# A change to a kernel

A Trainium2 kernel in raw Bass. Each change is traced through the code before it is run; then its result is given, and at the end why.

## The inputs

The reference program's inputs, by name, type and shape:

~~~text
r_dense_features: float32 [2048, 128]
ids: int32 [2048, 26]
tbl_0: float32 [1000, 128]
tbl_1: float32 [1000, 128]
tbl_2: float32 [1000, 128]
tbl_3: float32 [1000, 128]
tbl_4: float32 [1250, 128]
tbl_5: float32 [1250, 128]
tbl_6: float32 [125000, 128]
tbl_7: float32 [1000, 128]
tbl_8: float32 [1000, 128]
tbl_9: float32 [1000, 128]
tbl_10: float32 [1250, 128]
tbl_11: float32 [12500, 128]
tbl_12: float32 [1000, 128]
tbl_13: float32 [1000, 128]
tbl_14: float32 [1250, 128]
tbl_15: float32 [12500, 128]
tbl_16: float32 [1250, 128]
tbl_17: float32 [1000, 128]
tbl_18: float32 [1250, 128]
tbl_19: float32 [1000, 128]
tbl_20: float32 [1250, 128]
tbl_21: float32 [12500, 128]
tbl_22: float32 [1250, 128]
tbl_23: float32 [1000, 128]
tbl_24: float32 [1000, 128]
tbl_25: float32 [12500, 128]
W_top1: float32 [607, 512]
b_top1: float32 [512]
W_top2: float32 [512, 256]
b_top2: float32 [256]
W_top3: float32 [256, 1]
~~~

## The kernel

This version passes the check below.

~~~python
import concourse.bass as bass
from concourse import mybir
from contextlib import ExitStack
P = 128
D = 128
BATCH = 2048
TILES = BATCH // P
TURNS = TILES // 2
SPAN = 2 * P
TABLES = 26
SLOTS = TABLES + 1
LOOKUP_TABLES = [0, 1, 2, 3, 7, 8, 9]
LOOKUPS = len(LOOKUP_TABLES)
LOOKUP_ROWS = 1000
BLOCK = 125
BLOCKS = LOOKUP_ROWS // BLOCK
COUPLES = -(-LOOKUPS // 2)
HOTS = 4
HOT_WAIT = [LOOKUPS - max(u for u in range(LOOKUPS) if u % HOTS == t) for t in range(HOTS)]
HOT_WAIT = [w + t for t, w in enumerate(HOT_WAIT)] + [HOTS] * (LOOKUPS - HOTS)
GATHER_TABLES = [t for t in range(TABLES) if t not in LOOKUP_TABLES]
GATHERS = len(GATHER_TABLES)
ROW_SLOTS = 1 + GATHERS
PACK = 4
PACKS = -(-ROW_SLOTS // PACK)
QUADS = 4
GROUPS = P // QUADS
HALF = GROUPS // 2
GRAM_COLS = SLOTS - 1
COLS = 7
TERMS = COLS + 1
HIDDEN1, HIDDEN2 = 512, 256
CHUNKS1, CHUNKS2 = HIDDEN1 // P, HIDDEN2 // P
STEPS = CHUNKS1 + CHUNKS2 + 1
WIDTH = BLOCKS * D
IN_VECT = SPAN * SLOTS // WIDTH
W_PLACES = 3
ITEMS = LOOKUPS + TERMS
assert LOOKUPS - IN_VECT == 1 and WIDTH == 2 * HIDDEN1
T_PACKS = [[2, 3], [2, 3, 4]]
BANK_ORDER = ([("lookup", t) for t in range(HOTS)] + [("pack", 0, k) for k in T_PACKS[0]]
              + [("lookup", t) for t in range(HOTS, LOOKUPS)] + [("pack", 1, k) for k in T_PACKS[1]])
assert len(BANK_ORDER) % 2 == 0 and COUPLES % 2 == 0
def build(nc, dense, ids, lookup_ids, gather_tables, lookup_tables, w_terms, b1, w2, b2, w3, out):
    fp32, f32r, i32 = mybir.dt.float32, mybir.dt.float32r, mybir.dt.int32
    ACT = mybir.ActivationFunctionType
    ALU = mybir.AluOpType
    with ExitStack() as ctx:
        def sbuf(name, shape, dtype=fp32):
            return ctx.enter_context(nc.sbuf_tensor(name, shape, dtype))
        def psum(name, shape):
            return ctx.enter_context(nc.psum_tensor(name, shape, fp32))
        def sem(name):
            return ctx.enter_context(nc.semaphore(name))
        idx = [sbuf(f"idx{b}", [P, TABLES], i32) for b in range(2)]
        rows = [sbuf(f"rows{b}", [P, ROW_SLOTS, D]) for b in range(2)]
        vecT = sbuf("vecT", [P, SPAN, SLOTS])
        terms_high = sbuf("terms_high", [P, TERMS, SPAN], f32r)
        terms_low = sbuf("terms_low", [P, TERMS, SPAN], f32r)
        h2 = sbuf("h2", [P, CHUNKS2, SPAN])
        y = sbuf("y", [1, SPAN])
        w1_high = sbuf("w1_high", [P, TERMS, HIDDEN1], f32r)
        w1_low = sbuf("w1_low", [P, TERMS, HIDDEN1], f32r)
        w_dense = sbuf("w_dense", [P, HIDDEN1])
        w2s = sbuf("w2s", [P, CHUNKS1, HIDDEN2])
        w3s = sbuf("w3s", [P, CHUNKS2])
        b1s = sbuf("b1s", [P, CHUNKS1])
        b2s = sbuf("b2s", [P, CHUNKS2])
        ident = sbuf("ident", [P, P])
        table_high = [sbuf(f"table_high{t}", [BLOCK, BLOCKS, D], f32r) for t in range(LOOKUPS)]
        table_low = [sbuf(f"table_low{t}", [BLOCK, BLOCKS, D], f32r) for t in range(LOOKUPS)]
        onehot = [sbuf(f"onehot{n}", [BLOCK, BLOCKS, SPAN], f32r) for n in range(HOTS)]
        row_number = sbuf("row_number", [P, BLOCKS])
        lids = sbuf("lids", [LOOKUPS, SPAN], i32)
        lidf = sbuf("lidf", [LOOKUPS, SPAN], f32r)
        pick = sbuf("pick", [LOOKUPS, LOOKUPS, P], f32r)
        terms = sbuf("terms", [P, TERMS, P])
        h1 = sbuf("h1", [P, CHUNKS1, SPAN])
        psT = [psum(f"psT{n}", [P, 512]) for n in range(2)]
        psI = [psum(f"psI{n}", [P, 512]) for n in range(2)]
        psG = [psum(f"psG{n}", [P, 512]) for n in range(2)]
        psM = [psum(f"psM{n}", [P, 512]) for n in range(2)]
        idx_in = [sem(f"idx_in{b}") for b in range(2)]
        dense_in = [sem(f"dense_in{b}") for b in range(2)]
        gathered = [sem(f"gathered{b}") for b in range(2)]
        gathering = sem("gathering")
        constants_in = sem("constants_in")
        lids_in = sem("lids_in")
        lids_taken = sem("lids_taken")
        item_in = [sem(f"item_in{n}") for n in range(ITEMS)]
        ident_zeroed = sem("ident_zeroed")
        ident_ready = sem("ident_ready")
        row_number_ready = sem("row_number_ready")
        pick_ready = sem("pick_ready")
        w_dense_ready = sem("w_dense_ready")
        item_high = sem("item_high")
        item_low = sem("item_low")
        terms_zeroed = sem("terms_zeroed")
        ids_spread = sem("ids_spread")
        onehot_ready = sem("onehot_ready")
        looked_up = sem("looked_up")
        lookup_moved = sem("lookup_moved")
        pack_ready = sem("pack_ready")
        packs_moved = [sem("even_packs_moved"), sem("odd_packs_moved")]
        gram_ready = sem("gram_ready")
        gram_moved = sem("gram_moved")
        terms_high_ready = sem("terms_high_ready")
        terms_low_ready = sem("terms_low_ready")
        mlp_ready = sem("mlp_ready")
        mlp_moved = sem("mlp_moved")
        y_stored = sem("y_stored")
        block = ctx.enter_context(nc.Block())
        def bank(*use):
            if use in BANK_ORDER:
                return psT[BANK_ORDER.index(use) % 2]
            return psG[use[2] % 2]
        def pack_slots(k):
            return min(PACK, ROW_SLOTS - k * PACK)
        def item(n):
            flat = "p j n -> p (j n)"
            if n < LOOKUPS:
                if n < IN_VECT:
                    raw = vecT[0:BLOCK, :, :].rearrange("p s v -> p (s v)")[:, n * WIDTH:(n + 1) * WIDTH]
                else:
                    raw = h1[0:BLOCK, :, :].rearrange(flat)
                return raw, table_high[n][:, :, :].rearrange(flat), table_low[n][:, :, :].rearrange(flat)
            w = n - LOOKUPS
            return w_dense[:, :] if w == COLS else w_place(w), w1_high[:, w, :], w1_low[:, w, :]
        def w_place(w):
            half = CHUNKS1 // 2
            place = [h1[:, 0:half, :], h1[:, half:CHUNKS1, :], h2[:, :, :]][w % W_PLACES]
            return place.rearrange("p j n -> p (j n)")
        @block.sync
        def _(sp):
            def load_idx(turn, b):
                sp.dma_start(idx[b][:, :], ids[bass.ds(turn * SPAN + b * P, P), :]).then_inc(idx_in[b], 16)
            def load_dense(turn, b):
                sp.dma_start(rows[b][:, 0, :], dense[bass.ds(turn * SPAN + b * P, P), :]).then_inc(dense_in[b], 16)
            def load_lids(turn):
                sp.dma_start(lids[:, :], lookup_ids[:, bass.ds(turn * SPAN, SPAN)]).then_inc(lids_in, 16)
            load_idx(0, 0)
            load_lids(0)
            load_idx(0, 1)
            load_dense(0, 0)
            load_dense(0, 1)
            for n in range(ITEMS):
                if n < LOOKUPS:
                    src = lookup_tables[n].rearrange("(k p) d -> p k d", p=BLOCK)
                    sp.dma_start(item(n)[0].rearrange("p (k d) -> p k d", k=BLOCKS), src).then_inc(item_in[n], 16)
                else:
                    w = n - LOOKUPS
                    if w == COLS:
                        sp.dma_start(w_dense[:, :], w_terms[:, w, :]).then_inc(item_in[n], 16)
                        w += 1
                    if w != W_PLACES - 1:
                        sp.wait_ge(item_low, LOOKUPS + max(0, w - W_PLACES + 1))
                    sp.dma_start(w_place(w), w_terms[:, w, :]).then_inc(item_in[n], 16)
                if n == LOOKUPS - 1:
                    sp.wait_ge(lids_taken, 1)
                    load_lids(1)
                    sp.wait_ge(gathered[0], 16 * GATHERS)
                    load_idx(1, 0)
            def loads(turn, more, first=False):
                for b in range(2):
                    if not (b == 0 and first):
                        sp.wait_ge(gathered[b], turn * (16 * GATHERS))
                        load_idx(turn, b)
                    sp.wait_ge(pack_ready, turn * (2 * PACKS) - (1 - b) * PACKS)
                    load_dense(turn, b)
                    if b == 0 and more:
                        sp.wait_ge(lids_taken, turn + 1)
                        load_lids(turn + 1)
            loads(1, True, True)
            with sp.Fori(2, TURNS - 1) as turn:
                loads(turn, True)
            loads(TURNS - 1, False)
        @block.gpsimd
        def _(pool):
            def gather(b):
                for s, t in enumerate(gather_tables):
                    f = GATHER_TABLES[s]
                    pool.indirect_dma_start(
                        out=rows[b][:, 1 + s, :], out_offset=None, in_=t,
                        in_offset=bass.IndirectOffsetOnAxis(ap=idx[b][:, f:f + 1], axis=0),
                    ).then_inc(gathered[b], 16)
            pool.memset(ident[:, :], 0.0).then_inc(ident_zeroed, 1)
            pool.iota(row_number[:, :], pattern=[[BLOCK, BLOCKS]], base=0, channel_multiplier=1,
                      allow_small_or_imprecise_dtypes=True).then_inc(row_number_ready, 1)
            pool.memset(terms[:, :, :], 0.0).then_inc(terms_zeroed, 1)
            pool.wait_ge(ident_zeroed, 1)
            pool.affine_select(out=ident[:, :], in_=ident[:, :], compare_op=ALU.not_equal, fill=1.0,
                               base=0, pattern=[[-1, P]], channel_multiplier=1).then_inc(ident_ready, 1)
            pool.wait_ge(idx_in[0], 16)
            gather(0)
            pool.wait_ge(idx_in[1], 16)
            gather(1)
            with pool.Fori(1, TURNS) as turn:
                for b in range(2):
                    pool.wait_ge(idx_in[b], turn * 16 + 16)
                    pool.wait_ge(pack_ready, turn * (2 * PACKS) - (1 - b) * PACKS)
                    pool.sem_inc(gathering, 1)
                    gather(b)
        @block.tensor
        def _(pe):
            def spread_ids(turn, q, first=False):
                if q >= 2:
                    pe.wait_ge(onehot_ready, turn * LOOKUPS + 2 * (q - 1))
                elif not first:
                    pe.wait_ge(onehot_ready, turn * LOOKUPS - (LOOKUPS - 2 * (COUPLES - 1) if q == 0 else 0))
                for n in range(min(2, LOOKUPS - 2 * q)):
                    last = pe.matmul(psI[q % 2][:, n * SPAN:(n + 1) * SPAN], pick[:, 2 * q + n, :],
                                     lidf[:, :], start=True, stop=True)
                last.then_inc(ids_spread, 1)
            def wait_packs(turn, b, n):
                odd = (n - 1) % 2
                each = PACKS // 2 if odd else -(-PACKS // 2)
                pe.wait_ge(packs_moved[odd], turn * (2 * each) + b * each + (n + 1) // 2)
            def bank_empty(turn, *use, first=False):
                if use not in BANK_ORDER:
                    b, k = use[1:]
                    if k >= PACK:
                        wait_packs(turn, b, k - PACK + 1)
                    elif b == 1 or not first:
                        pe.wait_ge(gram_moved, turn * 4 + 2 * b - 1 + k % 2)
                    return
                at = BANK_ORDER.index(use) - 2
                if at >= 0:
                    before = BANK_ORDER[at]
                    if before[0] == "lookup":
                        pe.wait_ge(lookup_moved, turn * LOOKUPS + before[1] + 1)
                    else:
                        wait_packs(turn, before[1], before[2] + 1)
            def look_up(turn, t, first=False):
                bank_empty(turn, "lookup", t)
                if first:
                    pe.wait_ge(item_low, t + 1)
                pe.wait_ge(onehot_ready, turn * LOOKUPS + t + 1)
                o = bank("lookup", t)[:, 0:SPAN]
                for k in range(BLOCKS):
                    hot = onehot[t % HOTS][:, k, :]
                    pe.matmul(o, table_high[t][:, k, :], hot, start=k == 0, stop=False)
                    last = pe.matmul(o, table_low[t][:, k, :], hot, start=False, stop=k == BLOCKS - 1)
                last.then_inc(looked_up, 1)
            def transpose(turn, b, first=False):
                pe.wait_ge(gathered[b], turn * (16 * GATHERS) + 16 * GATHERS)
                pe.wait_ge(dense_in[b], turn * 16 + 16)
                for k in range(PACKS):
                    bank_empty(turn, "pack", b, k, first=first)
                    for s in range(pack_slots(k)):
                        last = pe.transpose(bank("pack", b, k)[:, s * P:(s + 1) * P],
                                            rows[b][:, k * PACK + s, :], ident[:, :])
                    last.then_inc(pack_ready, 1)
            def gram(turn, b, half):
                if half == 0:
                    wait_packs(turn, b, PACKS - 1)
                    wait_packs(turn, b, PACKS)
                    pe.wait_ge(lookup_moved, turn * LOOKUPS + LOOKUPS)
                for g in range(HALF):
                    for s in range(QUADS):
                        at = b * P + GROUPS * s + HALF * half + g
                        last = pe.matmul(
                            psG[half][32 * s:32 * s + SLOTS, g * GRAM_COLS:(g + 1) * GRAM_COLS],
                            vecT[:, at, :], vecT[:, at, 1:SLOTS], start=True, stop=True)
                last.then_inc(gram_ready, 1)
            def layer1(m, c):
                if c == 0:
                    pe.wait_ge(terms_high_ready, m * 2 + 2)
                if c >= 2:
                    pe.wait_ge(mlp_moved, m * STEPS + c - 1)
                w = slice(c * P, (c + 1) * P)
                o = psM[c % 2][:, 0:SPAN]
                for j in range(TERMS):
                    pe.matmul(o, w1_high[:, j, w], terms_high[:, j, :], start=j == 0, stop=False)
                    pe.matmul(o, w1_low[:, j, w], terms_high[:, j, :], start=False, stop=False)
                if c == 0:
                    pe.wait_ge(terms_low_ready, m * 2 + 2)
                for j in range(TERMS):
                    last = pe.matmul(o, w1_high[:, j, w], terms_low[:, j, :], start=False, stop=j == TERMS - 1)
                last.then_inc(mlp_ready, 1)
            def layer2(m, c):
                pe.wait_ge(mlp_moved, m * STEPS + CHUNKS1)
                for k in range(CHUNKS1):
                    last = pe.matmul(psM[c % 2][:, 0:SPAN], w2s[:, k, c * P:(c + 1) * P], h1[:, k, :],
                                     start=k == 0, stop=k == CHUNKS1 - 1)
                last.then_inc(mlp_ready, 1)
            def layer3(m):
                pe.wait_ge(mlp_moved, m * STEPS + CHUNKS1 + CHUNKS2)
                for k in range(CHUNKS2):
                    last = pe.matmul(psM[0][0:1, 0:SPAN], w3s[:, k:k + 1], h2[:, k, :],
                                     start=k == 0, stop=k == CHUNKS2 - 1)
                last.then_inc(mlp_ready, 1)
            pe.wait_ge(pick_ready, 1)
            pe.wait_ge(lids_taken, 1)
            spread_ids(0, 0, True)
            spread_ids(0, 1, True)
            look_up(0, 0, True)
            look_up(0, 1, True)
            spread_ids(0, 2)
            look_up(0, 2, True)
            look_up(0, 3, True)
            spread_ids(0, 3)
            pe.wait_ge(ident_ready, 1)
            transpose(0, 0, True)
            for t in range(HOTS, LOOKUPS):
                look_up(0, t, True)
            pe.wait_ge(lids_taken, 2)
            spread_ids(1, 0)
            spread_ids(1, 1)
            gram(0, 0, 0)
            gram(0, 0, 1)
            transpose(0, 1)
            spread_ids(1, 2)
            gram(0, 1, 0)
            gram(0, 1, 1)
            spread_ids(1, 3)
            pe.wait_ge(item_low, ITEMS)
            pe.wait_ge(constants_in, 16 * 4)
            def turn_up_to_packs(turn, more):
                for t in range(HOTS):
                    look_up(turn, t)
                transpose(turn, 0)
                look_up(turn, 4)
                layer1(turn - 1, 0)
                look_up(turn, 5)
                if more:
                    pe.wait_ge(lids_taken, turn + 2)
                    spread_ids(turn + 1, 0)
                layer1(turn - 1, 1)
                look_up(turn, 6)
                if more:
                    spread_ids(turn + 1, 1)
                gram(turn, 0, 0)
                layer1(turn - 1, 2)
                gram(turn, 0, 1)
                layer1(turn - 1, 3)
                transpose(turn, 1)
            with pe.Fori(1, TURNS - 1) as turn:
                turn_up_to_packs(turn, True)
                layer2(turn - 1, 0)
                spread_ids(turn + 1, 2)
                gram(turn, 1, 0)
                layer2(turn - 1, 1)
                gram(turn, 1, 1)
                spread_ids(turn + 1, 3)
                layer3(turn - 1)
            last_turn = TURNS - 1
            turn_up_to_packs(last_turn, False)
            gram(last_turn, 1, 0)
            gram(last_turn, 1, 1)
            for m in range(last_turn - 1, last_turn + 1):
                if m == last_turn:
                    pe.wait_ge(mlp_moved, m * STEPS)
                    for c in range(CHUNKS1):
                        layer1(m, c)
                for c in range(CHUNKS2):
                    layer2(m, c)
                layer3(m)
        @block.vector
        def _(dve):
            def pack(turn, b, first=False):
                if not first:
                    dve.wait_ge(gram_moved, turn * 4 - 2 + 2 * b)
                for k in range(0, PACKS, 2):
                    n = pack_slots(k)
                    dve.wait_ge(pack_ready, turn * (2 * PACKS) + b * PACKS + k + 1)
                    dve.tensor_copy(vecT[:, b * P:(b + 1) * P, k * PACK:k * PACK + n],
                                    bank("pack", b, k)[:, 0:n * P].rearrange("d (s p) -> d p s", s=n))\
                       .then_inc(packs_moved[0], 1)
            def make_onehot(turn, t, first=False):
                dve.wait_ge(ids_spread, turn * COUPLES + t // 2 + 1)
                if not first:
                    dve.wait_ge(looked_up, turn * LOOKUPS + t + 1 - HOT_WAIT[t])
                for k in range(BLOCKS):
                    last = dve.tensor_scalar(onehot[t % HOTS][:, k, :],
                                             psI[(t // 2) % 2][0:BLOCK, (t % 2) * SPAN:(t % 2 + 1) * SPAN],
                                             row_number[0:BLOCK, k:k + 1], None, ALU.is_equal)
                last.then_inc(onehot_ready, 1)
            def low_item(n):
                raw, high, low = item(n)
                if n == ITEMS - 1:
                    dve.wait_ge(item_in[n], 2 * 16)
                    dve.tensor_tensor(w_dense[:, :], w_dense[:, :], w_place(COLS + 1), ALU.add)\
                       .then_inc(w_dense_ready, 1)
                dve.wait_ge(item_high, n + 1)
                dve.tensor_tensor(low, raw, high.bitcast(fp32), ALU.subtract).then_inc(item_low, 1)
            def low_terms(tile, b):
                dve.wait_ge(terms_high_ready, tile + 1)
                at = slice(b * P, (b + 1) * P)
                dve.tensor_tensor(terms_low[:, :, at], terms[:, :, :], terms_high[:, :, at].bitcast(fp32),
                                  ALU.subtract).then_inc(terms_low_ready, 1)
            dve.wait_ge(ident_ready, 1)
            dve.tensor_copy(pick[:, :, :],
                            ident[0:LOOKUPS, 0:LOOKUPS].unsqueeze(2).to_broadcast([LOOKUPS, LOOKUPS, P]))\
               .then_inc(pick_ready, 1)
            dve.wait_ge(lids_in, 16)
            dve.tensor_copy(lidf[:, :], lids[:, :]).then_inc(lids_taken, 1)
            dve.wait_ge(row_number_ready, 1)
            for t in range(HOTS - 1):
                make_onehot(0, t, True)
                low_item(t)
            make_onehot(0, HOTS - 1, True)
            for t in range(HOTS - 1, LOOKUPS):
                low_item(t)
            make_onehot(0, 4)
            pack(0, 0, True)
            make_onehot(0, 5)
            for n in range(LOOKUPS, LOOKUPS + 3):
                low_item(n)
            make_onehot(0, 6)
            for n in range(LOOKUPS + 3, LOOKUPS + 6):
                low_item(n)
            make_onehot(1, 0)
            for n in range(LOOKUPS + 6, ITEMS):
                low_item(n)
            make_onehot(1, 1)
            pack(0, 1, True)
            low_terms(0, 0)
            make_onehot(1, 2)
            make_onehot(1, 3)
            def one_turn(turn, more):
                make_onehot(turn, 4)
                make_onehot(turn, 5)
                pack(turn, 0)
                low_terms(turn * 2 - 1, 1)
                make_onehot(turn, 6)
                if more:
                    make_onehot(turn + 1, 0)
                    make_onehot(turn + 1, 1)
                    make_onehot(turn + 1, 2)
                pack(turn, 1)
                low_terms(turn * 2, 0)
            with dve.Fori(1, TURNS - 1) as turn:
                one_turn(turn, True)
                make_onehot(turn + 1, 3)
            one_turn(TURNS - 1, False)
            low_terms(TURNS * 2 - 1, 1)
        @block.scalar
        def _(act):
            def take_lids(turn):
                act.wait_ge(lids_in, turn * 16 + 16)
                act.wait_ge(ids_spread, turn * COUPLES)
                act.activation(lidf[:, :], lids[:, :], ACT.Copy).then_inc(lids_taken, 1)
            def high_item(n):
                raw, high, _ = item(n)
                if n == ITEMS - 1:
                    act.wait_ge(w_dense_ready, 1)
                else:
                    act.wait_ge(item_in[n], 16)
                act.activation(high, raw, ACT.Copy).then_inc(item_high, 1)
            def move_lookup(turn, t):
                act.wait_ge(looked_up, turn * LOOKUPS + t + 1)
                act.activation(vecT[:, :, ROW_SLOTS + t], bank("lookup", t)[:, 0:SPAN], ACT.Copy)\
                   .then_inc(lookup_moved, 1)
            def pack(turn, b):
                for k in range(1, PACKS, 2):
                    n = pack_slots(k)
                    act.wait_ge(pack_ready, turn * (2 * PACKS) + b * PACKS + k + 1)
                    act.activation(vecT[:, b * P:(b + 1) * P, k * PACK:k * PACK + n],
                                   bank("pack", b, k)[:, 0:n * P].rearrange("d (s p) -> d p s", s=n), ACT.Copy)\
                       .then_inc(packs_moved[1], 1)
            def spread(turn, b, half, first=False):
                if half == 0 and not first:
                    act.wait_ge(terms_low_ready, turn * 2 + b)
                act.wait_ge(gram_ready, turn * 4 + 2 * b + half + 1)
                if half == 0:
                    act.activation(terms[:, COLS, :], vecT[:, b * P:(b + 1) * P, 0], ACT.Copy)
                for r in range(QUADS):
                    n = min(COLS, GRAM_COLS - COLS * r)
                    for s in range(QUADS):
                        at = GROUPS * s + HALF * half
                        last = act.activation(
                            terms[32 * r:32 * r + SLOTS, 0:n, at:at + HALF],
                            psG[half][32 * s:32 * s + SLOTS, 0:HALF * GRAM_COLS]
                            .rearrange("f (g v) -> f v g", v=GRAM_COLS)[:, COLS * r:COLS * r + n, :], ACT.Copy)
                last.then_inc(gram_moved, 1)
            def high_terms(turn, b, first=False):
                act.wait_ge(gram_moved, turn * 4 + 2 * b + 2)
                if not first:
                    act.wait_ge(mlp_ready, (turn - 1) * STEPS + CHUNKS1)
                act.activation(terms_high[:, :, b * P:(b + 1) * P], terms[:, :, :], ACT.Copy)\
                   .then_inc(terms_high_ready, 1)
            def relu1(m, c):
                act.wait_ge(mlp_ready, m * STEPS + c + 1)
                act.activation(h1[:, c, :], psM[c % 2][:, 0:SPAN], ACT.Relu, bias=b1s[:, c:c + 1])\
                   .then_inc(mlp_moved, 1)
            def relu2(m, c):
                act.wait_ge(mlp_ready, m * STEPS + CHUNKS1 + c + 1)
                act.activation(h2[:, c, :], psM[c % 2][:, 0:SPAN], ACT.Relu, bias=b2s[:, c:c + 1])\
                   .then_inc(mlp_moved, 1)
            def store_y(m):
                act.wait_ge(mlp_ready, m * STEPS + STEPS)
                act.wait_ge(y_stored, m * 16 + 16)
                act.activation(y[:, :], psM[0][0:1, 0:SPAN], ACT.Copy).then_inc(mlp_moved, 1)
                act.wait_ge(mlp_moved, m * STEPS + STEPS)
                act.dma_start(out[:, bass.ds(m * SPAN, SPAN)], y[:, :]).then_inc(y_stored, 16)
            act.sem_inc(y_stored, 16)
            act.dma_start(w3s[:, :], w3).then_inc(constants_in, 16)
            act.dma_start(b1s[:, :], b1).then_inc(constants_in, 16)
            act.dma_start(b2s[:, :], b2).then_inc(constants_in, 16)
            act.dma_start(w2s[:, :, :], w2.rearrange("(k p) n -> p k n", p=P)).then_inc(constants_in, 16)
            for n in range(LOOKUPS):
                high_item(n)
            act.wait_ge(item_low, IN_VECT)
            for t in range(HOTS):
                move_lookup(0, t)
            take_lids(1)
            pack(0, 0)
            move_lookup(0, 4)
            for n in range(LOOKUPS, LOOKUPS + 3):
                high_item(n)
            move_lookup(0, 5)
            for n in range(LOOKUPS + 3, LOOKUPS + 6):
                high_item(n)
            move_lookup(0, 6)
            act.wait_ge(constants_in, 16 * 4)
            act.wait_ge(terms_zeroed, 1)
            spread(0, 0, 0, True)
            spread(0, 0, 1)
            for n in range(LOOKUPS + 6, ITEMS):
                high_item(n)
            high_terms(0, 0, True)
            pack(0, 1)
            spread(0, 1, 0)
            spread(0, 1, 1)
            high_terms(0, 1, True)
            def turn_up_to_packs(turn, more):
                pack(turn, 0)
                move_lookup(turn, 4)
                if more:
                    take_lids(turn + 1)
                relu1(turn - 1, 0)
                move_lookup(turn, 5)
                relu1(turn - 1, 1)
                move_lookup(turn, 6)
                spread(turn, 0, 0)
                relu1(turn - 1, 2)
                spread(turn, 0, 1)
                relu1(turn - 1, 3)
                high_terms(turn, 0)
                pack(turn, 1)
            for t in range(HOTS):
                move_lookup(1, t)
            with act.Fori(1, TURNS - 1) as turn:
                turn_up_to_packs(turn, True)
                relu2(turn - 1, 0)
                spread(turn, 1, 0)
                relu2(turn - 1, 1)
                spread(turn, 1, 1)
                high_terms(turn, 1)
                move_lookup(turn + 1, 0)
                store_y(turn - 1)
                for t in range(1, HOTS):
                    move_lookup(turn + 1, t)
            last_turn = TURNS - 1
            turn_up_to_packs(last_turn, False)
            spread(last_turn, 1, 0)
            spread(last_turn, 1, 1)
            high_terms(last_turn, 1)
            for m in range(last_turn - 1, last_turn + 1):
                if m == last_turn:
                    for c in range(CHUNKS1):
                        relu1(m, c)
                for c in range(CHUNKS2):
                    relu2(m, c)
                store_y(m)
            act.wait_ge(y_stored, 16 * (TURNS + 1))
def kernel(**inputs):
    import numpy as np
    import concourse.bacc as bacc
    from concourse.bass_utils import run_bass_kernel_spmd
    nc = bacc.Bacc("TRN2", target_bir_lowering=False, num_devices=1)
    arrays = {}
    def give(name, a):
        a = np.ascontiguousarray(a)
        arrays[name] = a
        return nc.dram_tensor(name, a.shape, mybir.dt.from_np(a.dtype), kind="ExternalInput").ap()
    vector_of_slot = [0] + [1 + t for t in GATHER_TABLES + LOOKUP_TABLES]
    w1 = np.asarray(inputs["W_top1"])
    n_pairs = SLOTS * (SLOTS - 1) // 2
    row_of_pair = {}
    for f in range(SLOTS):
        for g in range(f + 1, SLOTS):
            row_of_pair[f, g] = D + len(row_of_pair)
    w_terms = np.zeros((P, COLS + 2, HIDDEN1), w1.dtype)
    for f in range(SLOTS):
        for g in range(f + 1, SLOTS):
            r, j = divmod(g - 1, COLS)
            u, v = sorted((vector_of_slot[f], vector_of_slot[g]))
            w_terms[32 * r + f, j] = w1[row_of_pair[u, v]]
    w_terms[:, COLS] = w1[:D]
    w_terms[:, COLS + 1] = w1[D + n_pairs:]
    ids = np.asarray(inputs["ids"])
    out = nc.dram_tensor("y_out", (1, BATCH), mybir.dt.float32, kind="ExternalOutput").ap()
    build(nc,
          give("dense", inputs["r_dense_features"]), give("ids", ids),
          give("lookup_ids", ids[:, LOOKUP_TABLES].T),
          [give(f"tbl_{t}", inputs[f"tbl_{t}"]) for t in GATHER_TABLES],
          [give(f"tbl_{t}", inputs[f"tbl_{t}"]) for t in LOOKUP_TABLES],
          give("w_terms", w_terms),
          give("b1", np.asarray(inputs["b_top1"]).reshape(CHUNKS1, P).T),
          give("w2", inputs["W_top2"]),
          give("b2", np.asarray(inputs["b_top2"]).reshape(CHUNKS2, P).T),
          give("w3", np.asarray(inputs["W_top3"]).reshape(CHUNKS2, P).T),
          out)
    r = run_bass_kernel_spmd(nc, [arrays], core_ids=[0])
    return r.results[0]["y_out"].reshape(BATCH, 1)
~~~

## The check

Each version is built for the chip and then run in the instruction-level simulator with its race detector on. The run must end, and the outputs must be finite and agree with the reference within bounds. A version can fail by a data race, a semaphore race, a deadlock, NaN or inf, wrong values, a read of memory that it has not written, or a refusal by the build. The simulator fills memory that was never written with NaN and refuses most reads of bytes that still belong to an earlier tile. The race detector takes semaphore waits and drains, with what follows from them, as order. Queue order serves between TensorE's matmuls and transposes, except in the row-tile case below; on another engine it does not order a compute instruction's write after an earlier compute instruction's read, whatever the distance. It also counts as data races, when nothing orders them, two engines on one PSUM bank and 32-partition quadrant, reads included; two matmuls from different row tiles of one tiling mode into one bank and quadrant; and two Pool instructions in which different Q7 cores both read or both write the same 16 partitions, the cores being counted from each operand's start partition. A wait on an engine's compute instruction covers its earlier compute instructions. Most reads of SBUF or PSUM bytes last written under another tensor's name are refused, padding included.

## Change 1, to the kernel above

~~~diff
--- before.py
+++ after.py
@@ -9,6 +9,8 @@
 SPAN = 2 * P
 TABLES = 26
 SLOTS = TABLES + 1
+TWICE = 4
+PLACES = SLOTS + TWICE
 LOOKUP_TABLES = [0, 1, 2, 3, 7, 8, 9]
 LOOKUPS = len(LOOKUP_TABLES)
 LOOKUP_ROWS = 1000
@@ -26,17 +28,33 @@
 QUADS = 4
 GROUPS = P // QUADS
 HALF = GROUPS // 2
-GRAM_COLS = SLOTS - 1
-COLS = 7
+ROWS = P // QUADS
+TOP = ROWS // 2
+COLS = 5
 TERMS = COLS + 1
+WHOLE_MOVES = [(2, 0, 0, 1, 5, PLACES), (3, 0, 5, 1, 2, PLACES), (3, 2, 23, 1, 3, PLACES),
+               (0, 0, 13, 1, 5, PLACES), (1, 0, 18, 1, 5, PLACES)]
+TOP_MOVES = [(3, 0, 12, 14, 2, TOP), (2, 0, 7, 1, 5, TOP)]
+LAST_MOVE = (3, 1, 5, 1, 2, 6)
+def pair_places():
+    place = {}
+    for r, to, col, step, count, rows in WHOLE_MOVES + TOP_MOVES + [LAST_MOVE]:
+        for n in range(count):
+            for p in range(rows):
+                place[ROWS * r + p, to + n] = (p % SLOTS, col + n * step)
+    of_pair = {}
+    for at, (f, g) in place.items():
+        if f != g:
+            of_pair[min(f, g), max(f, g)] = at
+    assert len(of_pair) == SLOTS * (SLOTS - 1) // 2
+    return of_pair
 HIDDEN1, HIDDEN2 = 512, 256
 CHUNKS1, CHUNKS2 = HIDDEN1 // P, HIDDEN2 // P
 STEPS = CHUNKS1 + CHUNKS2 + 1
 WIDTH = BLOCKS * D
-IN_VECT = SPAN * SLOTS // WIDTH
-W_PLACES = 3
+W_PLACES = 5
 ITEMS = LOOKUPS + TERMS
-assert LOOKUPS - IN_VECT == 1 and WIDTH == 2 * HIDDEN1
+assert TWICE == PACK and LOOKUPS * WIDTH <= SPAN * PLACES
 T_PACKS = [[2, 3], [2, 3, 4]]
 BANK_ORDER = ([("lookup", t) for t in range(HOTS)] + [("pack", 0, k) for k in T_PACKS[0]]
               + [("lookup", t) for t in range(HOTS, LOOKUPS)] + [("pack", 1, k) for k in T_PACKS[1]])
@@ -54,11 +72,11 @@
             return ctx.enter_context(nc.semaphore(name))
         idx = [sbuf(f"idx{b}", [P, TABLES], i32) for b in range(2)]
         rows = [sbuf(f"rows{b}", [P, ROW_SLOTS, D]) for b in range(2)]
-        vecT = sbuf("vecT", [P, SPAN, SLOTS])
+        vecT = sbuf("vecT", [P, SPAN, PLACES])
         terms_high = sbuf("terms_high", [P, TERMS, SPAN], f32r)
         terms_low = sbuf("terms_low", [P, TERMS, SPAN], f32r)
         h2 = sbuf("h2", [P, CHUNKS2, SPAN])
-        y = sbuf("y", [1, SPAN])
+        y = sbuf("y", [P, 2])
         w1_high = sbuf("w1_high", [P, TERMS, HIDDEN1], f32r)
         w1_low = sbuf("w1_low", [P, TERMS, HIDDEN1], f32r)
         w_dense = sbuf("w_dense", [P, HIDDEN1])
@@ -76,6 +94,7 @@
         pick = sbuf("pick", [LOOKUPS, LOOKUPS, P], f32r)
         terms = sbuf("terms", [P, TERMS, P])
         h1 = sbuf("h1", [P, CHUNKS1, SPAN])
+        w_room = sbuf("w_room", [P, CHUNKS1, SPAN])
         psT = [psum(f"psT{n}", [P, 512]) for n in range(2)]
         psI = [psum(f"psI{n}", [P, 512]) for n in range(2)]
         psG = [psum(f"psG{n}", [P, 512]) for n in range(2)]
@@ -95,7 +114,8 @@
         w_dense_ready = sem("w_dense_ready")
         item_high = sem("item_high")
         item_low = sem("item_low")
-        terms_zeroed = sem("terms_zeroed")
+        whole_moved = sem("whole_moved")
+        tops_moved = sem("tops_moved")
         ids_spread = sem("ids_spread")
         onehot_ready = sem("onehot_ready")
         looked_up = sem("looked_up")
@@ -119,16 +139,14 @@
         def item(n):
             flat = "p j n -> p (j n)"
             if n < LOOKUPS:
-                if n < IN_VECT:
-                    raw = vecT[0:BLOCK, :, :].rearrange("p s v -> p (s v)")[:, n * WIDTH:(n + 1) * WIDTH]
-                else:
-                    raw = h1[0:BLOCK, :, :].rearrange(flat)
+                raw = vecT[0:BLOCK, :, :].rearrange("p s v -> p (s v)")[:, n * WIDTH:(n + 1) * WIDTH]
                 return raw, table_high[n][:, :, :].rearrange(flat), table_low[n][:, :, :].rearrange(flat)
             w = n - LOOKUPS
             return w_dense[:, :] if w == COLS else w_place(w), w1_high[:, w, :], w1_low[:, w, :]
         def w_place(w):
             half = CHUNKS1 // 2
-            place = [h1[:, 0:half, :], h1[:, half:CHUNKS1, :], h2[:, :, :]][w % W_PLACES]
+            place = [h1[:, 0:half, :], h1[:, half:CHUNKS1, :], h2[:, :, :], w_room[:, 0:half, :],
+                     w_room[:, half:CHUNKS1, :]][w % W_PLACES]
             return place.rearrange("p j n -> p (j n)")
         @block.sync
         def _(sp):
@@ -152,8 +170,8 @@
                     if w == COLS:
                         sp.dma_start(w_dense[:, :], w_terms[:, w, :]).then_inc(item_in[n], 16)
                         w += 1
-                    if w != W_PLACES - 1:
-                        sp.wait_ge(item_low, LOOKUPS + max(0, w - W_PLACES + 1))
+                    if w >= W_PLACES:
+                        sp.wait_ge(item_low, LOOKUPS + w - W_PLACES + 1)
                     sp.dma_start(w_place(w), w_terms[:, w, :]).then_inc(item_in[n], 16)
                 if n == LOOKUPS - 1:
                     sp.wait_ge(lids_taken, 1)
@@ -186,7 +204,6 @@
             pool.memset(ident[:, :], 0.0).then_inc(ident_zeroed, 1)
             pool.iota(row_number[:, :], pattern=[[BLOCK, BLOCKS]], base=0, channel_multiplier=1,
                       allow_small_or_imprecise_dtypes=True).then_inc(row_number_ready, 1)
-            pool.memset(terms[:, :, :], 0.0).then_inc(terms_zeroed, 1)
             pool.wait_ge(ident_zeroed, 1)
             pool.affine_select(out=ident[:, :], in_=ident[:, :], compare_op=ALU.not_equal, fill=1.0,
                                base=0, pattern=[[-1, P]], channel_multiplier=1).then_inc(ident_ready, 1)
@@ -213,7 +230,7 @@
                 last.then_inc(ids_spread, 1)
             def wait_packs(turn, b, n):
                 odd = (n - 1) % 2
-                each = PACKS // 2 if odd else -(-PACKS // 2)
+                each = PACKS // 2 if odd else (PACKS + 1) // 2
                 pe.wait_ge(packs_moved[odd], turn * (2 * each) + b * each + (n + 1) // 2)
             def bank_empty(turn, *use, first=False):
                 if use not in BANK_ORDER:
@@ -259,8 +276,8 @@
                     for s in range(QUADS):
                         at = b * P + GROUPS * s + HALF * half + g
                         last = pe.matmul(
-                            psG[half][32 * s:32 * s + SLOTS, g * GRAM_COLS:(g + 1) * GRAM_COLS],
-                            vecT[:, at, :], vecT[:, at, 1:SLOTS], start=True, stop=True)
+                            psG[half][ROWS * s:ROWS * s + PLACES, g * SLOTS:(g + 1) * SLOTS],
+                            vecT[:, at, :], vecT[:, at, 0:SLOTS], start=True, stop=True)
                 last.then_inc(gram_ready, 1)
             def layer1(m, c):
                 if c == 0:
@@ -285,9 +302,10 @@
                 last.then_inc(mlp_ready, 1)
             def layer3(m):
                 pe.wait_ge(mlp_moved, m * STEPS + CHUNKS1 + CHUNKS2)
-                for k in range(CHUNKS2):
-                    last = pe.matmul(psM[0][0:1, 0:SPAN], w3s[:, k:k + 1], h2[:, k, :],
-                                     start=k == 0, stop=k == CHUNKS2 - 1)
+                for n in range(2):
+                    for k in range(CHUNKS2):
+                        last = pe.matmul(psM[0][:, n:n + 1], h2[:, k, n * P:(n + 1) * P], w3s[:, k:k + 1],
+                                         start=k == 0, stop=k == CHUNKS2 - 1)
                 last.then_inc(mlp_ready, 1)
             pe.wait_ge(pick_ready, 1)
             pe.wait_ge(lids_taken, 1)
@@ -325,10 +343,10 @@
                 if more:
                     pe.wait_ge(lids_taken, turn + 2)
                     spread_ids(turn + 1, 0)
-                layer1(turn - 1, 1)
                 look_up(turn, 6)
                 if more:
                     spread_ids(turn + 1, 1)
+                layer1(turn - 1, 1)
                 gram(turn, 0, 0)
                 layer1(turn - 1, 2)
                 gram(turn, 0, 1)
@@ -360,12 +378,12 @@
             def pack(turn, b, first=False):
                 if not first:
                     dve.wait_ge(gram_moved, turn * 4 - 2 + 2 * b)
-                for k in range(0, PACKS, 2):
+                for k in range(1, PACKS, 2):
                     n = pack_slots(k)
                     dve.wait_ge(pack_ready, turn * (2 * PACKS) + b * PACKS + k + 1)
                     dve.tensor_copy(vecT[:, b * P:(b + 1) * P, k * PACK:k * PACK + n],
                                     bank("pack", b, k)[:, 0:n * P].rearrange("d (s p) -> d p s", s=n))\
-                       .then_inc(packs_moved[0], 1)
+                       .then_inc(packs_moved[1], 1)
             def make_onehot(turn, t, first=False):
                 dve.wait_ge(ids_spread, turn * COUPLES + t // 2 + 1)
                 if not first:
@@ -407,10 +425,10 @@
             for n in range(LOOKUPS, LOOKUPS + 3):
                 low_item(n)
             make_onehot(0, 6)
-            for n in range(LOOKUPS + 3, LOOKUPS + 6):
+            for n in range(LOOKUPS + 3, LOOKUPS + 5):
                 low_item(n)
             make_onehot(1, 0)
-            for n in range(LOOKUPS + 6, ITEMS):
+            for n in range(LOOKUPS + 5, ITEMS):
                 low_item(n)
             make_onehot(1, 1)
             pack(0, 1, True)
@@ -452,27 +470,39 @@
                 act.activation(vecT[:, :, ROW_SLOTS + t], bank("lookup", t)[:, 0:SPAN], ACT.Copy)\
                    .then_inc(lookup_moved, 1)
             def pack(turn, b):
-                for k in range(1, PACKS, 2):
+                for k in range(0, PACKS, 2):
                     n = pack_slots(k)
                     act.wait_ge(pack_ready, turn * (2 * PACKS) + b * PACKS + k + 1)
-                    act.activation(vecT[:, b * P:(b + 1) * P, k * PACK:k * PACK + n],
-                                   bank("pack", b, k)[:, 0:n * P].rearrange("d (s p) -> d p s", s=n), ACT.Copy)\
-                       .then_inc(packs_moved[1], 1)
+                    for to in [0, SLOTS] if k == 0 else [k * PACK]:
+                        last = act.activation(vecT[:, b * P:(b + 1) * P, to:to + n],
+                                              bank("pack", b, k)[:, 0:n * P].rearrange("d (s p) -> d p s", s=n),
+                                              ACT.Copy)
+                    last.then_inc(packs_moved[0], 1)
             def spread(turn, b, half, first=False):
                 if half == 0 and not first:
                     act.wait_ge(terms_low_ready, turn * 2 + b)
                 act.wait_ge(gram_ready, turn * 4 + 2 * b + half + 1)
                 if half == 0:
                     act.activation(terms[:, COLS, :], vecT[:, b * P:(b + 1) * P, 0], ACT.Copy)
-                for r in range(QUADS):
-                    n = min(COLS, GRAM_COLS - COLS * r)
-                    for s in range(QUADS):
-                        at = GROUPS * s + HALF * half
-                        last = act.activation(
-                            terms[32 * r:32 * r + SLOTS, 0:n, at:at + HALF],
-                            psG[half][32 * s:32 * s + SLOTS, 0:HALF * GRAM_COLS]
-                            .rearrange("f (g v) -> f v g", v=GRAM_COLS)[:, COLS * r:COLS * r + n, :], ACT.Copy)
-                last.then_inc(gram_moved, 1)
+                def move(quadrants, moves):
+                    for r, to, col, step, count, rows in moves:
+                        for s in quadrants:
+                            at = GROUPS * s + HALF * half
+                            gram = psG[half][ROWS * s:ROWS * s + rows, 0:HALF * SLOTS]\
+                                .rearrange("f (g v) -> f v g", v=SLOTS)
+                            last = act.activation(
+                                terms[ROWS * r:ROWS * r + rows, to:to + count, at:at + HALF],
+                                gram[:, col:col + (count - 1) * step + 1:step, :], ACT.Copy)
+                    return last
+                quadrants = range(QUADS)
+                done = turn * 4 + 2 * b + half + 1
+                move(quadrants, WHOLE_MOVES[:3]).then_inc(whole_moved, 1)
+                move(quadrants, WHOLE_MOVES[3:4])
+                act.wait_ge(whole_moved, done)
+                move(quadrants, TOP_MOVES).then_inc(tops_moved, 1)
+                move(quadrants, WHOLE_MOVES[4:])
+                act.wait_ge(tops_moved, done)
+                move(quadrants, [LAST_MOVE]).then_inc(gram_moved, 1)
             def high_terms(turn, b, first=False):
                 act.wait_ge(gram_moved, turn * 4 + 2 * b + 2)
                 if not first:
@@ -490,9 +520,9 @@
             def store_y(m):
                 act.wait_ge(mlp_ready, m * STEPS + STEPS)
                 act.wait_ge(y_stored, m * 16 + 16)
-                act.activation(y[:, :], psM[0][0:1, 0:SPAN], ACT.Copy).then_inc(mlp_moved, 1)
+                act.activation(y[:, :], psM[0][:, 0:2], ACT.Copy).then_inc(mlp_moved, 1)
                 act.wait_ge(mlp_moved, m * STEPS + STEPS)
-                act.dma_start(out[:, bass.ds(m * SPAN, SPAN)], y[:, :]).then_inc(y_stored, 16)
+                act.dma_start(out[:, bass.ds(m * 2, 2)], y[:, :]).then_inc(y_stored, 16)
             act.sem_inc(y_stored, 16)
             act.dma_start(w3s[:, :], w3).then_inc(constants_in, 16)
             act.dma_start(b1s[:, :], b1).then_inc(constants_in, 16)
@@ -500,7 +530,7 @@
             act.dma_start(w2s[:, :, :], w2.rearrange("(k p) n -> p k n", p=P)).then_inc(constants_in, 16)
             for n in range(LOOKUPS):
                 high_item(n)
-            act.wait_ge(item_low, IN_VECT)
+            act.wait_ge(item_low, LOOKUPS)
             for t in range(HOTS):
                 move_lookup(0, t)
             take_lids(1)
@@ -509,14 +539,13 @@
             for n in range(LOOKUPS, LOOKUPS + 3):
                 high_item(n)
             move_lookup(0, 5)
-            for n in range(LOOKUPS + 3, LOOKUPS + 6):
+            for n in range(LOOKUPS + 3, LOOKUPS + 5):
                 high_item(n)
             move_lookup(0, 6)
             act.wait_ge(constants_in, 16 * 4)
-            act.wait_ge(terms_zeroed, 1)
             spread(0, 0, 0, True)
             spread(0, 0, 1)
-            for n in range(LOOKUPS + 6, ITEMS):
+            for n in range(LOOKUPS + 5, ITEMS):
                 high_item(n)
             high_terms(0, 0, True)
             pack(0, 1)
@@ -530,8 +559,8 @@
                     take_lids(turn + 1)
                 relu1(turn - 1, 0)
                 move_lookup(turn, 5)
+                move_lookup(turn, 6)
                 relu1(turn - 1, 1)
-                move_lookup(turn, 6)
                 spread(turn, 0, 0)
                 relu1(turn - 1, 2)
                 spread(turn, 0, 1)
@@ -582,15 +611,13 @@
         for g in range(f + 1, SLOTS):
             row_of_pair[f, g] = D + len(row_of_pair)
     w_terms = np.zeros((P, COLS + 2, HIDDEN1), w1.dtype)
-    for f in range(SLOTS):
-        for g in range(f + 1, SLOTS):
-            r, j = divmod(g - 1, COLS)
-            u, v = sorted((vector_of_slot[f], vector_of_slot[g]))
-            w_terms[32 * r + f, j] = w1[row_of_pair[u, v]]
+    for (f, g), (partition, column) in pair_places().items():
+        u, v = sorted((vector_of_slot[f], vector_of_slot[g]))
+        w_terms[partition, column] = w1[row_of_pair[u, v]]
     w_terms[:, COLS] = w1[:D]
     w_terms[:, COLS + 1] = w1[D + n_pairs:]
     ids = np.asarray(inputs["ids"])
-    out = nc.dram_tensor("y_out", (1, BATCH), mybir.dt.float32, kind="ExternalOutput").ap()
+    out = nc.dram_tensor("y_out", (P, TILES), mybir.dt.float32, kind="ExternalOutput").ap()
     build(nc,
           give("dense", inputs["r_dense_features"]), give("ids", ids),
           give("lookup_ids", ids[:, LOOKUP_TABLES].T),
@@ -603,4 +630,4 @@
           give("w3", np.asarray(inputs["W_top3"]).reshape(CHUNKS2, P).T),
           out)
     r = run_bass_kernel_spmd(nc, [arrays], core_ids=[0])
-    return r.results[0]["y_out"].reshape(BATCH, 1)
+    return r.results[0]["y_out"].T.reshape(BATCH, 1)
~~~

### Trace

1. The diff, in order.
   - Constants: `PLACES` = 31, `ROWS` = 32, `TOP` = 16, `COLS` 7→5, `TERMS` 8→6, move lists, `pair_places`, `W_PLACES` 5, `ITEMS` 13.
   - Buffers: `vecT` gets 31 columns, `y` becomes [128, 2], `w_room` is new.
   - Semaphores: `terms_zeroed` goes; `whole_moved` and `tops_moved` come.
   - `item`/`w_place`: all seven raw tables lie in `vecT`; weight places use h1, h2 and `w_room`. The sync wait becomes `w >= W_PLACES`.
   - Pool: `pool.memset(terms...)` is removed.
   - PE: `gram` writes 31 rows by 27 columns per item; `layer3` has swapped operands; `layer1(…,1)` comes later.
   - DVE and ACT swap odd and even packs; ACT writes pack 0 twice.
   - `spread` uses move lists; `store_y` and the output take a [128, 16] layout.
   - Item loops are split at 5; the host-side weights use `pair_places`.

2. Does the assert in `pair_places` hold?
   - Whole columns 13..22, 24 and 25 cover every pair that has one of those members.
   - Quadrant 2 keeps columns 7..11 on rows 0..15 and columns 0..4 on rows 16..30, which are vectors 16..26 and 0..3.
   - Quadrant 3 column 0 holds 12 (rows 0..15) and 5 (rows 16..30). Column 1 holds 5 (rows 0..5), 26 (rows 6..15) and 6 (rows 16..30). Column 2 holds 6 (rows 0..5) and 23 (rows 6..30).
   - Pairs left to test: (0,26) is row 26 of column 0; (4,23) and (5,23) are row 23 of columns 4 and 5; (5,6) is row 5 of column 6; 7..12 meet 0..12 through rows 0..15.
   - All 351 pairs exist, so the assert passes.

3. Bootstrap storage. Raw tables need 7·1024 = 7168 of 7936 elements.
   - Can DVE `pack(0, 0)` overwrite a raw table still being read? It writes s < 128, flat elements below 3968, which are items 0..3. It waits `pack_ready` ≥ 2, set by transposes queued behind `look_up(0, 3, True)`, which waited `item_low` ≥ 4. Each low item waited on its high item.
   - `pack(0, 1)` follows `look_up(0, 6, True)`, hence `item_low` ≥ 7. ACT waits `item_low` ≥ 7 before its first `vecT` write. Closed.

4. Weight places: w = 0..4 go to five distinct fresh places. At w = 5, `w_dense` is loaded, then w = 6 waits `item_low` ≥ 7+6−5+1 = 9, so item 8, which used place 1, is finished. `low_item(12)` waits 2·16 for both loads. `relu1` writes h1 only after PE saw `item_low` ≥ 13. Closed.

5. Pack exchange. `PACKS` = 5; ACT moves k = 0, 2, 4 (three increments) and DVE moves k = 1, 3 (two), as `wait_packs` counts with `each` 3 and 2. The double write fills columns 27..30, and the increment sits on the later instruction.
   - Does ACT's next `pack` overwrite `vecT[..., 0]` while `spread`'s copy still reads it? `high_terms` waits `gram_moved` ≥ turn·4+2b+2, an increment of a later ACT instruction, so the copy is covered. PE's gram reads are covered by `gram_ready`. Ordered.

6. Gram: 16·27 = 432 fp32 columns fit one bank of 512. Outputs start at 0/32/64/96 with 31 rows, in separate quadrants, and each matmul is a single start/stop. The moves read at most rows 0..30, all written.

7. `spread` ordering: each call raises `whole_moved` and `tops_moved` once. For turn 0, b 0, half 0, `done` = 1; for turn 3, b 1, half 1, it is 16, after sixteen calls. Overwrites by `TOP_MOVES` follow the `whole_moved` wait, which covers the first three whole moves. `LAST_MOVE` overlaps quadrant 3 columns 1 and 2; the `tops_moved` wait covers both predecessors. No race here.

8. Who writes every byte of `terms`? Readers are `act.activation(terms_high[:, :, b * P:(b + 1) * P], terms[:, :, :], ACT.Copy)` and `low_terms`, over all 128 partitions and six columns.
   - Column 5 is copied from `vecT` on all 128 partitions.
   - Columns 0..4 are written only by `terms[ROWS * r:ROWS * r + rows, to:to + count, at:at + HALF]`. The largest `rows` is `PLACES` = 27+4 = 31.
   - Quadrant 0 therefore covers partitions 0..30, quadrant 1 covers 32..62, quadrant 2 covers 64..94 and quadrant 3 covers 96..126. `TOP_MOVES` reach row 15 and `LAST_MOVE` row 5.
   - Partitions 31, 63, 95 and 127 of columns 0..4 have no writer. The earlier version had only 27 rows per quadrant but zeroed the whole of `terms` first; that memset and its wait are gone.

9. Do the unwritten bytes matter? The simulator holds NaN there. `high_terms(0, 0, True)` copies NaN into `terms_high`, partition 31, columns 0..4. `layer1` then contracts `w1_high[:, j, w]` with `terms_high[:, j, :]` over all 128 partitions. `w_terms` is zero at those places, but zero times NaN is NaN, and the sum spreads it to every hidden unit of every sample. No partition slice excludes those rows. The Trainium skill states a matmul is `lhsT.T @ rhs`, so the contracted partitions all enter.

10. Remaining places.
   - `layer3`: stationary h2 128×128, moving w3 one column, outputs psM[0] columns 0 and 1. The second start clears written-bits in the bank, per the Trainium skill's PSUM page, but only after column 0's group has finished, and data stay. Columns 2m and 2m+1 match the host transpose.
   - `layer1(…,1)` and `relu1(…,1)` move alike on PE and ACT, so no cycle forms.
   - Space per partition: `vecT` +4096 and `w_room` +4096; `terms_high`/`terms_low` −4096, `terms` −1024, w1 pair −8192; `y` shrinks. The total falls.

11. Weighing: ordering, counts, space and pair coverage close. The uncovered fourth-partition rows of `terms` are met on every schedule, in the first `high_terms`, before any output. The effect is NaN carried through layer 1 into all outputs. A report as a read of never-written memory is the near alternative, since the cause is the same bytes; NaN fill makes NaN the expected form.

Verdict before the run: it produces NaN or inf (chance of passing: 4 in 100).

### Result

The version read memory that it had not written, or went out of bounds.

~~~text
RuntimeError: Attempt to read data for sbuf tensor terms (id: 45) accessed memory that's partially uninitialized
~~~

## Trying a fix

Steps 8 and 9 found this fault. The message names `terms`, whose partitions 31, 63, 95 and 127 in columns 0..4 have no writer; `high_terms` likely made the refused read. A repair has to supply finite values there: zeros from one `memset`, ordered before the first `spread`.

~~~diff
--- before.py
+++ after.py
@@ -115,4 +115,5 @@
         item_high = sem("item_high")
         item_low = sem("item_low")
+        terms_zeroed = sem("terms_zeroed")
         whole_moved = sem("whole_moved")
         tops_moved = sem("tops_moved")
@@ -205,4 +206,5 @@
             pool.iota(row_number[:, :], pattern=[[BLOCK, BLOCKS]], base=0, channel_multiplier=1,
                       allow_small_or_imprecise_dtypes=True).then_inc(row_number_ready, 1)
+            pool.memset(terms[:, :, :], 0.0).then_inc(terms_zeroed, 1)
             pool.wait_ge(ident_zeroed, 1)
             pool.affine_select(out=ident[:, :], in_=ident[:, :], compare_op=ALU.not_equal, fill=1.0,
@@ -544,4 +546,5 @@
             move_lookup(0, 6)
             act.wait_ge(constants_in, 16 * 4)
+            act.wait_ge(terms_zeroed, 1)
             spread(0, 0, 0, True)
             spread(0, 0, 1)
~~~

The `memset` gives every byte of `terms` a value, and no move touches the four spare partitions afterwards, so they stay zero in every turn against zero weights. `terms_zeroed` orders it before ACT's first write; later readers follow from that. One semaphore and no storage are added, and the Pool instruction waits on nothing, so no cycle forms. The remaining risk is a second fault in the new moves or the swapped `layer3`, none of which shows in the code. Chance of passing: 91 in 100.

The patched version passed the check.

The pass confirms that `terms` was the fault: with the zeros in place the read is accepted and the outputs agree. It cures the fault, not the report alone; the patched version was not run on a chip. It gives up the removal of the Pool `memset`, and ACT's first `spread` waits for Pool again. The forecast's "they stay zero" and "zero weights" hold for columns 0 to 4 only; column 5 is copied whole from `vecT`, on the four spare partitions too, and has real weights. No run tested a memset of fewer columns.

## Why change 1 failed

The rule is the check's: most reads of memory never written are refused, this activation's among them, whatever weight would multiply it. Before the change, `pool.memset(terms[:, :, :], 0.0)` and ACT's wait on `terms_zeroed` covered the rows that its 27-row moves left out.

On a chip (not run) the rows hold leftovers. `w_terms` is zero there, so finite leftovers add nothing, while NaN or infinity would reach every hidden unit of the sample.

The trace in hindsight. Step 8 decided it and holds, but the form forecast was wrong. Step 9 is false for the simulator in "copies NaN into `terms_high`": the read of `terms` was refused, so no NaN travelled on. Step 11 is false in "NaN carried through layer 1 into all outputs" and "NaN fill makes NaN the expected form", since the check refuses the read itself, and in "fourth-partition rows", which are the last row of each quadrant. The pair coverage, the 16 calls, the `item_low` wait of 9 and the space sums recount correctly. The patched version, with only the zeroing and its wait added, settles the doubts closed in steps 3 to 7 and 10 for the simulator.

To carry over. When a change removes a clearing memset, count the rows and columns that the remaining writes fill against those that every later read spans. Zero weights over an unwritten row do not make the read legal.
